# A change to a kernel

A Trainium2 kernel in raw Bass. Each change is traced through the code before it is run; then its result is given, and at the end why.

## The inputs

From the reference program:

~~~python
kernel_name = 'mk_flamingo_gated_d2_seqx_r4_3ed9f8'
~~~

The reference program's inputs, by name, type and shape:

~~~text
x: float32 [4, 512, 256]
ctx_1024: float32 [4, 1601, 256]
mask_1x1xSxS2_ik0: int32 [1, 1, 512, 1601]
g_xattn: float32 [2]
g_ffn: float32 [2]
L0_xattn_Wq: float32 [256, 1024]
L0_xattn_Wk: float32 [256, 1024]
L0_xattn_Wv: float32 [256, 1024]
L0_xattn_Wo: float32 [1024, 256]
L0_ffn_qw: float32 [256, 256]
L0_ffn_qb: float32 [256]
L0_ffn_kw: float32 [256, 64]
L0_ffn_kb: float32 [64]
L0_ffn_vw: float32 [256, 64]
L0_ffn_vb: float32 [64]
L0_ffn_ow: float32 [256, 256]
L0_ffn_ob: float32 [256]
L0_ffn_gate_w: float32 [256, 8]
L0_ffn_w1: float32 [8, 256, 512]
L0_ffn_w2: float32 [8, 512, 256]
L0_ffn_norm1_w: float32 [256]
L0_ffn_norm2_w: float32 [256]
L1_xattn_w_out: float32 [256, 256]
L1_xattn_b_out: float32 [256]
L1_ffn_W_qkv: float32 [256, 768]
L1_ffn_b_qkv: float32 [768]
L1_ffn_W_gate: float32 [256, 8]
L1_ffn_b_gate: float32 [8]
L1_ffn_W_experts: float32 [8, 256, 256]
L1_ffn_b_experts: float32 [8, 256]
~~~

## The kernel

This version passes the check below. Parts that the changes do not touch are left out, as marked.

~~~python
import math
import numpy as np
import concourse.bass as bass
from concourse import mybir
from contextlib import ExitStack
from itertools import product
B, S, D = 4, 512, 256
CTX = 1601
HEADS = 16
WIDE = 64
SLIM = 16
KV_HEADS = 4
EXPERTS, FFN = 8, 512
CAPACITY = int(1.25 * B * S * 2 / EXPERTS)
P = 128
BANK = 512
QT = S // P
FT = D // P
LN_EPS, RMS_EPS = 1e-5, 1e-6
MASKED = -1e20
GROUP = 4
PAD = P // GROUP
PAIRS = HEADS // 2
CTX_TILE = 124
CTX_TILES = [(k, min(CTX_TILE, CTX - k)) for k in range(0, CTX, CTX_TILE)]
CHUNK = 401
CTX_CHUNKS = [400 * c for c in range(4)]
MASKED_SECOND = CTX - 2 * CHUNK
SELF_TILES = [(k, P) for k in range(0, S, P)]
NKT = len(CTX_TILES)
GROUPS = HEADS // GROUP
RING = 3
SLOTTED = EXPERTS * CAPACITY
TOKENS = CAPACITY // P
HALF = CAPACITY // 2
HOP = 0.2
SLACK_1 = 0.1
SLACK_3 = 0.5
AHEAD = 0.5
# ... lines 40 to 48 left out
ALU, ACT, AX = mybir.AluOpType, mybir.ActivationFunctionType, mybir.AxisListType
C_IDENT, C_TIE, C_EARLIER, C_STRIP, C_SCATTER = 0, P, P + EXPERTS, 2 * P + EXPERTS, (2 + GROUPS) * P + EXPERTS
C_BASE = C_SCATTER + GROUP * SLIM
C_SPARE = C_BASE + EXPERTS
C_ALL = C_SPARE + QT
STRIP = np.array([PAD * h + 1 + d for h in range(GROUP) for d in range(SLIM)])
KV_MAJOR = np.array([[(GROUP * kv + j) * SLIM + d for kv in range(KV_HEADS) for d in range(SLIM)] for j in range(GROUPS)])
HEAD_MAJOR = np.arange(D).reshape(GROUPS, GROUP * SLIM)
def lay_out(inputs):
    def a(name):
        return np.asarray(inputs[name])
    def tiles(w):
        return np.ascontiguousarray(w.reshape(-1, P, w.shape[-1]).transpose(1, 0, 2))
    def in_strips(w, places):
        out = np.zeros((w.shape[0], len(places), P), w.dtype)
        for g, place in enumerate(places):
            out[:, g, STRIP] = w[:, place]
        return out.reshape(w.shape[0], -1)
    def padded(w, places):
        out = np.zeros((len(places), P, w.shape[-1]), w.dtype)
        for g, place in enumerate(places):
            out[g, STRIP - 1] = w[place]
        return np.ascontiguousarray(out.transpose(1, 0, 2))
# ... lines 72 to 84 left out
    ctx = a("ctx_1024")
    ctx_v = np.ones((B, GROUPS, CTX, GROUP, PAD), np.float32)
    ctx_v[..., :SLIM] = ctx.reshape(B, CTX, GROUPS, GROUP, SLIM).transpose(0, 2, 1, 3, 4)
    ctx_k = np.zeros((B, GROUPS, P, CTX), np.float32)
    ctx_k[:, :, ::PAD] = 1
    ctx_k[:, :, STRIP] = ctx.reshape(B, CTX, GROUPS, GROUP * SLIM).transpose(0, 2, 3, 1)
    kw, wqkv = a("L0_ffn_kw"), a("L1_ffn_W_qkv")
    alone = [np.arange(KV_HEADS * SLIM)]
    arrays = {
        "x": a("x"), "ctx_v": ctx_v.reshape(B, GROUPS, CTX, GROUP * PAD), "ctx_k": ctx_k,
        "ctxT": np.ascontiguousarray(ctx.transpose(0, 2, 1)),
        "maskQ": np.ascontiguousarray(mask), "maskT": np.ascontiguousarray(mask.T),
# ... lines 97 to 117 left out
    def __init__(self, count):
        self.free, self.turn = [()] * count, 0
    def take(self):
        i = self.turn % len(self.free)
        self.turn += 1
        return i
class Step:
    def __init__(self, pe=0.0, use=(), slots=0, needs=(), name=None, early=0.0, mark=None, late=0.0, gap=0.0):
        self.pe, self.use, self.slots, self.needs, self.name = pe, use, slots, needs, name
        self.early, self.mark, self.late, self.gap = early, mark, late, gap
class Pace:
    def __init__(self):
        self.pe = 0.0
        self.lane = {"ve": 0.0, "sc": 0.0, "po": 0.0}
        self.ring = [0.0] * RING
        self.done, self.picked = {}, []
    def start(self, step):
        if any(unit not in self.done for unit in step.needs):
            return None
        at = max([self.pe] + [self.done[unit] for unit in step.needs]) if step.pe else max(
            [0.0] + [self.done[unit] for unit in step.needs])
        if step.slots:
            at = max(at, sorted(self.ring)[0], sorted(self.ring)[step.slots - 1] - step.gap)
        return at
    def wish(self, step):
        at = self.start(step)
        if at is not None and step.slots and step.use:
            at = max(at, self.lane[step.use[0][0]] - step.pe - AHEAD)
        return at
# ... lines 147 to 151 left out
        last, marked = end, end
# ... lines 153 to 167 left out
    def __init__(self, items, each, lead=0.0):
        self.items, self.each, self.lead, self.done = items, each, lead, 0.0
        self.step = next(items, None)
    def take(self, pace):
        pace.accept(self.step)
        self.done += max(self.step.pe, 0.05)
        self.step = next(self.items, None)
    def progress(self):
        return self.done / self.each - self.lead
def weave(streams, pace, slack):
    while any(s.step for s in streams):
        ready = [(pace.wish(s.step), s) for s in streams if s.step]
        ready = [(at, s) for at, s in ready if at is not None]
        first = max(min(at for at, s in ready), pace.pe)
        min((s for at, s in ready if at <= first + slack), key=Stream.progress).take(pace)
COUNTS = {
# ... lines 184 to 199 left out
LANES = ("tensor", "scalar", "vector", "pool")
def counted(unit):
    t, s, v, p = COUNTS[unit[0]] if unit[0] in COUNTS else (0, 0, 0, 0)
    if unit[0] == "scorea" and unit[3] == 0:
        p = 0
    if unit[0] in ("kproj", "vproj") and unit[3] == 1:
        s = 2
    return t, s, v, p
def landing(unit):
    k = unit[0]
    if k in ("load_pair", "load_wo", "load_we", "load_up", "load_down", "load_rows", "store_rows"):
        return f"{k}{unit[-1] % 2}", 1
    if k in ("load_k", "load_v"):
        return f"{k}{unit[2] % 2}", {"load_k": 1, "load_v": 2}[k]
    if k in ("load_x", "gather"):
        return f"{k}{unit[1]}", {"load_x": 1, "gather": 2 * QT}[k]
    fixed = {"load_const": 3, "load_small": 10, "load_ctxT": 1, "mask_keys_in": 2, "mask_rows_in": 1, "load_gqa": 3,
             "clear": 3, "scatter": 2 * QT, "load_w4": 2, "store_x": 1}
    alike = {"mask_keys_in": "mask_in", "mask_rows_in": "mask_in"}
    return (alike.get(k, k), fixed[k]) if k in fixed else None
# ... lines 220 to 223 left out
        self.slot, self.slot_free = {}, {}
# ... lines 225 to 228 left out
        for unit in self.order:
# ... lines 230 to 247 left out
    def in_slot(unit, lane):
        i = pace.picked[0]
        plan.bank[unit], plan.bank_free[unit] = i, slot_free[i]
        slot_free[i] = ((lane, unit),)
        return unit
    def in_slots(unit, first, second):
        i, j = pace.picked
        plan.bank[unit], plan.bank_free[unit], plan.second_free[unit] = (i, j), slot_free[i], slot_free[j]
        slot_free[i], slot_free[j] = ((first, unit),), ((second, unit),)
        return unit
    def on(unit, *marks):
        plan.tile_free[unit] = tuple(marks)
        return unit
    def emit(*units):
        order.extend(units)
        return units[-1]
    def pair_at(b, p, n):
        at = b * PAIRS + p + n
        return (at // PAIRS, at % PAIRS) if 0 <= at < B * PAIRS else None
    def group_at(b, g, n):
        at = b * GROUPS + g + n
        return (at // GROUPS, at % GROUPS) if 0 <= at < B * GROUPS else None
    def each_batch(items):
        for b in range(B):
            yield from items(b)
# ... lines 273 to 315 left out
            def values_of(k):
                unit = on(("pva", b, p, k), *pv_left)
                expo_a.free[plan.slot["scorea", b, p, k]] = (("tensor", unit), ("pool", ("scorea", b, p, max(k, 1))))
                return unit
# ... lines 320 to 376 left out
        unit = emit(in_slot(("rowb", blk, b, g), "vector"))
# ... lines 378 to 407 left out
    def project_out(blk, b, *needs):
        yield Step(7.2 if blk != 4 else 2.2, (("ve", 2.3),), 1,
                   (("pvb", blk, b, GROUPS - 1, (NKT if blk == 3 else QT) - 1),) + needs, ("outb", blk, b))
        unit = emit(in_slot(("outb", blk, b), "vector"))
        free[f"outT{blk}"] = (("tensor", unit),)
    def norm_turned(blk, b, needs, *marks):
        yield Step(use=(("ve", 3.0),), needs=needs, name=("ln", blk, b), late=2.0)
        emit(on(("ln", blk, b), *marks))
        yield Step(2.0, (("sc", 1.05),), 1, (("ln", blk, b),), ("turn", blk, b))
        emit(on(in_slot(("turn", blk, b), "scalar"), *free[f"xnT{blk}"]))
# ... lines 418 to 443 left out
        unit = emit(in_slot(("ranks", b), "vector"))
# ... lines 445 to 449 left out
        def turned(e):
            for f in range(FT):
                yield Step(1.3, (("sc", 0.7),), 1, (), ("turn_e", e, f))
                unit = emit(on(in_slot(("turn_e", e, f), "scalar"), *xT_free[e % 2]))
                if f == 1 and e + 2 < EXPERTS:
                    emit(on(("load_rows", e + 2), ("tensor", unit)))
        def risen(e):
            for m in range(FFN // P):
                yield Step(2.2, (("sc", 0.75),), 1, (("turn_e", e, 1),), ("up", e, m))
                unit = emit(on(in_slot(("up", e, m), "scalar"), *hidden_free[e % 2]))
                if m == FFN // P - 1:
                    xT_free[e % 2] = (("tensor", unit),)
                    if e + 2 < EXPERTS:
                        emit(on(("load_up", e + 2), ("tensor", unit)))
        def fallen(e):
            for j in range(2):
                yield Step(5.2 if j == 0 else 3.5, (("ve", 0.8),), 1, (("up", e, FFN // P - 1),))
                unit = emit(on(in_slot(("down", e, j), "vector"), *out_free[e % 2]))
                if j:
                    hidden_free[e % 2] = (("tensor", unit),)
                    store = emit(on(("store_rows", e), ("vector", unit)))
                    out_free[e % 2] = (("dma", store),)
                    if e + 2 < EXPERTS:
                        emit(on(("load_down", e + 2), ("tensor", unit)))
# ... lines 474 to 488 left out
        unit = emit(("mask_keys",))
        emit(on(("mask_rows_in",), ("vector", unit)))
        yield Step(use=(("ve", 4.0),), needs=(unit,), name=("mask_rows",))
        unit = emit(("mask_rows",))
# ... lines 493 to 500 left out
    def load_keys(b, g):
        emit(on(("load_k", b, g), *k3_free[g % 2]), on(("load_v", b, g), *v3_free[g % 2]))
    def mixes():
        for b in range(B):
            yield Step(use=(("ve", 4.2),), needs=(("max3", 0, 0, b, 0, 0),) if b else (), name=("mix", b), late=3.0)
            emit(("mix", b))
            yield Step(use=(("ve", 6.5),), needs=(("mix", b),), name=("rms2", b), late=2.0)
            emit(("rms2", b))
        emit(on(("load_w4",), *mixed), *(on(("load_we", 0, j), *mixed) for j in range(2)))
# ... lines 510 to 523 left out
    def three_used(b):
        for g in range(GROUPS):
            two_on = group_at(b, g, 2)
            yield from slim_main(3, b, g)
            if two_on:
                load_keys(*two_on)
    def four_made(b):
        yield from project_out(3, b, *((("turn", 3, b + 1),) if b + 1 < B else ()))
        yield from norm_turned(4, b, (("outb", 3, b),) + ((("outb", 4, b - 1),) if b else ()))
        if b == 0:
            emit(on(("ones", 4), *free["v4"]))
        for g in range(GROUPS):
            before = group_at(b, g, -2)
            yield Step(3.5, (("sc", 1.2), ("ve", 0.85)), 1,
                       (("turn", 4, b),) + ((("scoreb", 4, *before, QT - 1),) if before else ()), ("projqk", b, g))
            emit(on(in_slot(("projqk", b, g), "scalar"), *k4_free[g % 2], *free["b4"]))
            yield from slim_maxima(4, b, g)
    def four_used(b):
        yield Step(3.5, (("ve", 1.2),), 1, (("turn", 4, b),), ("v4", b))
        emit(on(in_slot(("v4", b), "vector"), *free["v4"]))
        for g in range(GROUPS):
            yield from slim_main(4, b, g)
        yield from project_out(4, b, ("expert4", b, EXPERTS - 1))
        emit(("store_x", b))
# ... lines 548 to 551 left out
        unit = emit(on(in_slot(("turn_comb", b), "scalar"), *free["raw_b"]))
# ... lines 553 to 581 left out
    def __init__(self, engine):
        self.engine, self.passed = engine, {}
    def wait_ge(self, sem, value):
        if value > self.passed.get(sem.name, 0):
            self.passed[sem.name] = value
            self.engine.wait_ge(sem, value)
def blocks(tile):
    return tile[:, :].rearrange("p (b r) -> p b r", r=32)
def flamingo(nc, t, out):
# ... lines 591 to 593 left out
    with ctx:
        def sb(name, shape, dt=F32):
            return ctx.enter_context(nc.sbuf_tensor(name, shape, dt))
# ... lines 597 to 600 left out
        consts = sb("consts", [P, C_ALL])
        ident_b = sb("ident_b", [P, P], BF16)
        select_b = sb("select_b", [P, P], BF16)
        earlier_b = sb("earlier_b", [P, P], BF16)
        ones_b = sb("ones_b", [P, P], BF16)
# ... lines 606 to 644 left out
        ring_t = ctx.enter_context(nc.psum_tensor("ring", [P, RING, 2 * BANK], F32))
        pv_t = ctx.enter_context(nc.psum_tensor("pv", [P, 2, BANK], F32))
        pv_a, pv_b = pv_t[:, 0, :], pv_t[:, 1, :]
        def part(area, first, *dims):
            ap = area[:, first:first + math.prod(dims)]
            if len(dims) == 2:
                return ap.rearrange("p (a b) -> p a b", a=dims[0])
            return ap if len(dims) == 1 else ap.rearrange("p (a b c) -> p a b c", a=dims[0], b=dims[1])
        def half(area, first, *dims):
            ap = area[:, first:first + (math.prod(dims) + 1) // 2].bitcast(BF16)[:, 0:math.prod(dims)]
            return ap if len(dims) == 1 else ap.rearrange("p (a b) -> p a b", a=dims[0])
        xnT_a = part(wide, 0, FT, S)
        ctxT = part(wide, 1024, FT, CTX)
        keys_a = part(wide, 4226, 2, CTX)
        queries_a = part(wide, 7428, 2, S)
        keys_ab = half(wide, 8452, CTX + 1)
        queries_ab = half(wide, 9253, S)
        values_a = part(wide, 9509, 2, NKT, P)
# ... lines 663 to 665 left out
        w_pair = part(wide, 17445, 2, 3, D)
        wo_pair = part(wide, 18981, 2, D)
        neg_cols_a = half(wide, 19493, QT, P)
        neg_rows = half(wide, 19749, 2, S)
        w1_sb = part(wide, 0, 2, FT, FFN)
        w2_sb = part(wide, 2048, 2, FFN // P, D)
        rows_out = part(wide, 4096, 2, TOKENS * D)
        rows_in = part(wide, 6656, 2, TOKENS, D)
        rows_inT = part(wide, 9216, 2, FT, CAPACITY)
        hidden = part(wide, 11776, 2, FFN // P, CAPACITY)
        gathered = [part(wide, 6656 + 2048 * b, 2, QT, D) for b in range(B)]
        exps_34 = part(wide, 0, 4 * GROUP, S)
        wqkv_sb = part(wide, 8192, FT, 2 * GROUPS * P + D)
        we_sb = part(wide, 10752, EXPERTS // 2, FT, D)
        b_exp = wide[0:EXPERTS, 12800:12800 + D]
        kq_4 = part(wide, 13056, 4 * S)
        kq_4b = half(wide, 15104, 2 * S)
        v_4 = part(wide, 15616, QT, HEADS, PAD)
        xn_3 = part(wide, 19712, QT, D)
        xnT_2 = part(slim, 0, FT, S)
        kq_2 = part(slim, 1024, (GROUPS + 1) * S)
        kq_2b = half(slim, 3584, (GROUPS + 1) * S)
        v_2 = part(slim, 4864, QT, KV_HEADS, PAD)
        exps_2 = part(slim, 5376, 2 * GROUP, S)
        gqa_w = part(slim, 12032, FT, (GROUPS + 1) * P + KV_HEADS * SLIM)
        w_out2 = part(slim, 13440, GROUPS, D)
        xn_a = part(slim, 14464, QT, D)
        maskT_sb = half(slim, 0, NKT, S)
        maskQ_sb = half(slim, 3328, QT, CTX)
        mask_keys_i = slim[:, 6656:6656 + NKT * S].bitcast(I32).rearrange("p (k n) -> p k n", k=NKT)
        mask_rows_i = slim[:, 6656:6656 + QT * CTX].bitcast(I32).rearrange("p (q n) -> p q n", q=QT)
        kq_3 = part(slim, 6656, 2 * (CTX + S))
        v_3 = part(slim, 10882, 2, NKT, GROUP * PAD)
        kq_3b = half(slim, 14210, CTX + S)
        w_out3 = part(slim, 15488, GROUPS, D)
        xnT_3 = part(slim, 16512, FT, S)
        max_junk = half(slim, 18560, 2 * CHUNK)
        neg_cols = {2: part(slim, 11520, QT, P), 3: part(slim, 17536, QT, P), 4: part(slim, 18048, QT, P)}
        outT_b = {2: part(slim, 9472, GROUPS, S), 3: part(wide, 17664, GROUPS, S),
                  4: src[:, 1:3, :, :].rearrange("p a q n -> p (a q n)").rearrange("p (g n) -> p g n", g=GROUPS)}
        xn_of = {4: src[:, 0, :, :], 3: xn_3}
        xnT_of = {1: xnT_a, 2: xnT_2, 20: xnT_2, 3: xnT_3,
                  4: src[:, 3, :, :].rearrange("p q n -> p (q n)").rearrange("p (f n) -> p f n", f=FT)}
        raw_of, pv_of = {2: raw_b, 3: raw_a, 4: raw_b}, {2: pv_b, 3: pv_a, 4: pv_b}
        combT = raw_b[0:EXPERTS, :]
        padded = nc.dram_tensor("padded_x", [SLOTTED + 2 * B * S, D], F32, kind="Internal").ap()
        answers = nc.dram_tensor("expert_rows", [SLOTTED, D], F32, kind="Internal").ap()
        full, tail_rows = NKT - 1, CTX_TILES[-1][1]
        done = {"tensor": ctx.enter_context(nc.semaphore("tensor_done")),
                "scalar": ctx.enter_context(nc.semaphore("scalar_done")),
                "vector": ctx.enter_context(nc.semaphore("vector_done")),
                "pool": ctx.enter_context(nc.semaphore("pool_done"))}
        landed = {name: ctx.enter_context(nc.semaphore("landed_" + name)) for name in plan.landings}
        tensor_done, scalar_done, vector_done, pool_done = (done[n] for n in LANES)
        def at(lane, *unit):
            if lane.endswith("_first"):
                lane = lane[:-6]
                return done[lane], plan.begin[lane, unit] + 1
            if lane == "dma":
                name, value = plan.landed[unit]
                return landed[name], value
            return done[lane], plan.end[lane, unit]
        def key_rows(ap):
            return (ap[0:full * CTX_TILE].rearrange("(k p) n -> p k n", p=CTX_TILE), ap[full * CTX_TILE:CTX])
        def keys_place(blk, g):
            if blk == 3:
                return kq_3[:, (g % 2) * (CTX + S):(g % 2) * (CTX + S) + CTX]
            if blk == 2:
                return kq_2[:, GROUPS * S:(GROUPS + 1) * S]
            return kq_4[:, (g % 2) * 2 * S + S:(g % 2) * 2 * S + 2 * S]
        def queries_place(blk, g):
            if blk == 3:
                return kq_3[:, (g % 2) * (CTX + S) + CTX:(g % 2 + 1) * (CTX + S)]
            if blk == 2:
                return kq_2[:, g * S:(g + 1) * S]
            return kq_4[:, (g % 2) * 2 * S:(g % 2) * 2 * S + S]
        def keys_low(blk):
            return {2: kq_2b[:, GROUPS * S:(GROUPS + 1) * S], 3: kq_3b[:, 0:CTX], 4: kq_4b[:, S:2 * S]}[blk]
        def queries_low(blk, g):
            return {2: kq_2b[:, g * S:(g + 1) * S], 3: kq_3b[:, CTX:CTX + S], 4: kq_4b[:, 0:S]}[blk]
        def wide_view(ap):
            return ap.unsqueeze(2).to_broadcast([P, QT, EXPERTS])
        def row_view(ap):
            return ap.unsqueeze(1).to_broadcast([P, QT, D])
        def pair_weights(p):
            return w_pair[:, p % 2, :, :].rearrange("p a (f n) -> p a f n", f=FT)
        def tiles_of(blk):
            return CTX_TILES if blk == 3 else SELF_TILES
        def value_columns(blk, g, k, kn, h):
            if blk == 3:
                return v_3[0:kn, g % 2, k, h * PAD:(h + 1) * PAD]
            return v_2[0:kn, k, h, :] if blk == 2 else v_4[0:kn, k, GROUP * g + h, :]
        def exps_first(unit):
            return GROUP * (slot_of[unit] + (2 if unit[1] == 4 else 0))
        def exps_tile(blk, b, g, k, h):
            return (exps_2 if blk == 2 else exps_34)[:, exps_first(("scoreb", blk, b, g, k)) + h, :]
        def maxima_done(blk, b, g):
            return at("vector", "negb", b, g) if blk == 3 else at("vector", "maxb", blk, b, g, QT - 1, 1)
        def slot_tile(unit):
            return ring_t[:, bank_of[unit], :]
        def head_bank(unit, h):
            return ring_t[:, bank_of[unit][h // 2], (h % 2) * BANK:(h % 2 + 1) * BANK]
        block = ctx.enter_context(nc.Block())
        @block.sync
        def _(sp):
            past = Past(sp)
            for unit in order:
                kind, a = unit[0], unit[1:]
                how = landing(unit)
                if how is None or kind in ("scatter", "gather"):
                    continue
                done_sem = landed[how[0]]
                for lane, other in plan.tile_free.get(unit, ()):
                    past.wait_ge(*at(lane, *other))
                if kind == "load_const":
                    sp.dma_start(consts[:, :], t["consts"]).then_inc(done_sem, 16)
                    sp.dma_start(gates[:, 0:2], t["g_xattn"].partition_broadcast(P)).then_inc(done_sem, 16)
                    sp.dma_start(gates[:, 2:4], t["g_ffn"].partition_broadcast(P)).then_inc(done_sem, 16)
                elif kind == "load_small":
                    sp.dma_start(gate_w0[:, :, :], t["gate0"]).then_inc(done_sem, 16)
                    sp.dma_start(gate_w1[:, :, :], t["gate1"]).then_inc(done_sem, 16)
                    sp.dma_start(qk_bias[:, :], t["qk_bias"]).then_inc(done_sem, 16)
                    for row, whole in ((row_ob, t["L0_ffn_ob"]), (row_n1, t["L0_ffn_norm1_w"]),
                                     (row_n2, t["L0_ffn_norm2_w"]), (row_bo, t["L1_xattn_b_out"]),
                                     (row_vb, t["L0_ffn_vb"]), (row_v1, t["L1_ffn_b_qkv"][2 * D:3 * D]),
                                     (row_bg, t["L1_ffn_b_gate"])):
                        sp.dma_start(row, whole.partition_broadcast(P)).then_inc(done_sem, 16)
                elif kind == "load_x":
                    b, = a
                    sp.dma_start(x_all[:, b, :, :], t["x"][b].rearrange("(q p) n -> p q n", p=P)).then_inc(done_sem, 16)
                elif kind == "load_ctxT":
                    b, = a
                    sp.dma_start(ctxT, t["ctxT"][b].rearrange("(f p) n -> p f n", p=P)).then_inc(done_sem, 16)
                elif kind == "load_pair":
                    b, p = a
                    sp.dma_start(w_pair[:, p % 2, :, :], t["w_pair"][p]).then_inc(done_sem, 16)
                elif kind == "load_wo":
                    b, p = a
                    sp.dma_start(wo_pair[:, p % 2, :], t["L0_xattn_Wo"][p * P:(p + 1) * P, :]).then_inc(done_sem, 16)
                elif kind == "load_gqa":
                    sp.dma_start(gqa_w, t["gqa_w"]).then_inc(done_sem, 16)
# ... lines 807 to 836 left out
                elif kind == "load_k":
                    b, g = a
                    sp.dma_start(keys_place(3, g), t["ctx_k"][b][g]).then_inc(done_sem, 16)
                elif kind == "load_v":
                    b, g = a
# ... lines 842 to 847 left out
                elif kind == "load_we":
                    b, j = a
                    first, own = 2 * j, 2 * (j % 2)
                    sp.dma_start(we_sb[:, own:own + 2], t["we"][:, first:first + 2]).then_inc(done_sem, 16)
                elif kind == "store_x":
                    b, = a
                    past.wait_ge(*at("vector", "outb", 4, b))
                    sp.dma_start(out[b].rearrange("(q p) n -> p q n", p=P), x_all[:, b, :, :]).then_inc(done_sem, 16)
            past.wait_ge(*at("dma", "store_x", B - 1))
        @block.tensor
        def _(pe):
            past = Past(pe)
            past.wait_ge(*at("vector", "setup"))
            for unit in order:
                kind, a = unit[0], unit[1:]
                if kind not in COUNTS or not COUNTS[kind][0]:
                    continue
                slot = None
                if unit in bank_of:
                    for lane, other in plan.bank_free[unit]:
                        past.wait_ge(*at(lane, *other))
                    slot = slot_tile(unit) if kind != "scoreb" else None
                if kind == "turn":
                    blk, b = a
                    xn = xn_a if blk == 1 else xn_of[blk] if blk in xn_of else src[:, b, :, :]
                    source = ("rms1", b) if blk == 20 else ("ln", blk, b)
                    for q in range(QT):
                        past.wait_ge(vector_done, plan.end["vector", source] - QT + 1 + q)
                        for f in range(FT):
                            last = pe.transpose(slot[:, f * S + q * P:f * S + (q + 1) * P], xn[:, q, f * P:(f + 1) * P], ident)
                    last.then_inc(tensor_done, 1)
                elif kind == "kproj":
                    b, p, c = a
                    past.wait_ge(*at("dma", "load_pair", b, p))
                    past.wait_ge(*at("dma", "load_ctxT", b))
                    for j in range(2):
                        c0 = CTX_CHUNKS[2 * c + j]
                        place = slot[:, j * BANK:j * BANK + CHUNK]
                        pe.matmul(place, pair_weights(p)[:, 1, 0, :], ctxT[:, 0, c0:c0 + CHUNK], start=True, stop=False)
                        last = pe.matmul(place, pair_weights(p)[:, 1, 1, :], ctxT[:, 1, c0:c0 + CHUNK], start=False, stop=True)
                    last.then_inc(tensor_done, 1)
                elif kind == "qproj":
                    b, p = a
                    past.wait_ge(*at("scalar", "turn", 1, b))
                    past.wait_ge(*at("dma", "load_pair", b, p))
                    pe.matmul(slot[:, 0:S], pair_weights(p)[:, 0, 0, :], xnT_a[:, 0, :], start=True, stop=False)
                    pe.matmul(slot[:, 0:S], pair_weights(p)[:, 0, 1, :], xnT_a[:, 1, :],
                              start=False, stop=True).then_inc(tensor_done, 1)
                elif kind == "vproj":
                    b, p, j = a
                    for i, (k0, kn) in enumerate(CTX_TILES[8 * j:8 * j + 8]):
                        place = slot[0:kn, i * P:(i + 1) * P]
                        pe.matmul(place, ctxT[:, 0, k0:k0 + kn], pair_weights(p)[:, 2, 0, :], start=True, stop=False)
                        last = pe.matmul(place, ctxT[:, 1, k0:k0 + kn], pair_weights(p)[:, 2, 1, :], start=False, stop=True)
                    last.then_inc(tensor_done, 1)
                elif kind == "maxa":
                    b, p, q, c = a
                    c0 = CTX_CHUNKS[c]
                    past.wait_ge(*at("vector", "qproj", b, p))
                    for h in range(2):
                        own = slice(64 * h, 64 * h + 64)
                        last = pe.matmul(slot[:, h * BANK:h * BANK + CHUNK], queries_ab[own, q * P:(q + 1) * P],
                                         keys_ab[own, c0:c0 + CHUNK], start=True, stop=True)
                    last.then_inc(tensor_done, 1)
                elif kind == "rowa":
                    b, p = a
                    past.wait_ge(*at("vector", "nega", b, p))
                    for q in range(QT):
                        last = pe.matmul(slot[:, q * P:(q + 1) * P], neg_cols_a[:, q, :], ident_b[:, :], start=True, stop=True)
                    last.then_inc(tensor_done, 1)
                elif kind == "scorea":
                    b, p, k = a
                    k0, kn = CTX_TILES[k]
                    past.wait_ge(*at("scalar", "qproj", b, p))
                    past.wait_ge(*at("scalar", "rowa", b, p))
                    for h in range(2):
                        own = slice(64 * h, 64 * h + 64)
                        pe.matmul(slot[0:kn, h * BANK:(h + 1) * BANK], keys_a[own, p % 2, k0:k0 + kn], queries_a[own, p % 2, :],
                                  start=True, stop=False)
                    for h in range(2):
                        own = slice(64 * h, 64 * h + 64)
                        last = pe.matmul(slot[0:kn, h * BANK:(h + 1) * BANK], select_b[own, 0:kn], neg_rows[own, p % 2, :],
                                         start=False, stop=True)
                    last.then_inc(tensor_done, 1)
                elif kind == "pva":
                    b, p, k = a
                    kn = CTX_TILES[k][1]
                    past.wait_ge(*at("scalar", "vproj", b, p, 1))
                    for lane, other in plan.tile_free[unit]:
                        past.wait_ge(*at(lane, *other))
                    past.wait_ge(*at("scalar", "scorea", b, p, k))
                    for h in range(2):
                        last = pe.matmul(pv_a[64 * h:64 * h + 64, :], values_a[0:kn, p % 2, k, 64 * h:64 * h + 64],
                                         exps_a[0:kn, slot_of["scorea", b, p, k], h * S:(h + 1) * S], start=k == 0, stop=k == NKT - 1)
                    last.then_inc(tensor_done, 1)
                elif kind == "suma":
                    b, p = a
                    past.wait_ge(*at("pool", "scorea", b, p, NKT - 1))
                    for h in range(2):
                        last = pe.matmul(slot[64 * h:64 * h + 64, 0:S], ones_f[0:CTX_TILE, :], sums[0:CTX_TILE, h * S:(h + 1) * S],
                                         start=True, stop=True)
                    last.then_inc(tensor_done, 1)
                elif kind == "outa":
                    b, p = a
                    past.wait_ge(*at("vector", "suma", b, p))
                    past.wait_ge(*at("dma", "load_wo", b, p))
                    for q in range(QT):
                        last = pe.matmul(slot[:, q * D:(q + 1) * D], outT_a[:, q * P:(q + 1) * P],
                                         wo_pair[:, p % 2, :], start=True, stop=True)
                    last.then_inc(tensor_done, 1)
                elif kind in ("projq", "projk"):
                    b, j = a if kind == "projq" else (a[0], 2)
                    past.wait_ge(*at("dma", "load_gqa"))
                    past.wait_ge(*at("scalar", "turn", 2, b))
                    for i in range(2 if kind == "projq" else 1):
                        c0 = (2 * j + i) * P
                        place = slot[:, i * BANK:(i + 1) * BANK]
                        pe.matmul(place, gqa_w[:, 0, c0:c0 + P], xnT_2[:, 0, :], start=True, stop=False)
                        last = pe.matmul(place, gqa_w[:, 1, c0:c0 + P], xnT_2[:, 1, :], start=False, stop=True)
                    last.then_inc(tensor_done, 1)
                elif kind == "projqk":
                    b, g = a
                    past.wait_ge(*at("dma", "load_w4"))
                    past.wait_ge(*at("scalar", "turn", 4, b))
                    for i in range(2):
                        c0 = (i * GROUPS + g) * P
                        place = slot[:, i * BANK:(i + 1) * BANK]
                        pe.matmul(place, wqkv_sb[:, 0, c0:c0 + P], xnT_of[4][:, 0, :], start=True, stop=False)
                        last = pe.matmul(place, wqkv_sb[:, 1, c0:c0 + P], xnT_of[4][:, 1, :], start=False, stop=True)
                    last.then_inc(tensor_done, 1)
                elif kind == "v2":
                    b, = a
                    kv, c0 = KV_HEADS * SLIM, (GROUPS + 1) * P
                    for k in range(QT):
                        place = slot[:, k * kv:(k + 1) * kv]
                        pe.matmul(place, xnT_2[:, 0, k * P:(k + 1) * P], gqa_w[:, 0, c0:c0 + kv], start=True, stop=False)
                        last = pe.matmul(place, xnT_2[:, 1, k * P:(k + 1) * P], gqa_w[:, 1, c0:c0 + kv], start=False, stop=True)
                    last.then_inc(tensor_done, 1)
                elif kind == "v4":
                    b, = a
                    past.wait_ge(*at("dma", "load_w4"))
                    past.wait_ge(*at("scalar", "turn", 4, b))
                    c0 = 2 * GROUPS * P
                    for k in range(QT):
                        place = slot[:, k * D:(k + 1) * D]
                        pe.matmul(place, xnT_of[4][:, 0, k * P:(k + 1) * P], wqkv_sb[:, 0, c0:c0 + D], start=True, stop=False)
                        last = pe.matmul(place, xnT_of[4][:, 1, k * P:(k + 1) * P], wqkv_sb[:, 1, c0:c0 + D], start=False, stop=True)
                    last.then_inc(tensor_done, 1)
                elif kind == "strip":
                    b, g = a
                    past.wait_ge(*at("scalar", "turn", 3, b))
                    pe.matmul(slot[:, 0:S], consts[:, C_STRIP + g * P:C_STRIP + (g + 1) * P], xnT_3[:, g // 2, :],
                              start=True, stop=True).then_inc(tensor_done, 1)
                elif kind == "max3":
                    b, g, q, h, c = a
                    past.wait_ge(*at("pool", "cast_k", b, g))
                    past.wait_ge(*at("vector", "strip", b, g))
                    own = slice(PAD * h, PAD * h + PAD)
                    for j in range(2):
                        c0 = c * MASKED_SECOND + j * CHUNK
                        last = pe.matmul(slot[:, j * BANK:j * BANK + CHUNK], queries_low(3, g)[own, q * P:(q + 1) * P],
                                         keys_low(3)[own, c0:c0 + CHUNK], start=True, stop=True)
                    last.then_inc(tensor_done, 1)
                elif kind == "maxb":
                    blk, b, g, q, hp = a
                    if blk == 2:
                        past.wait_ge(*at("vector", "projk", b))
                        past.wait_ge(*at("vector", "projq", b, g // 2))
                    else:
                        past.wait_ge(*at("vector", "projqk", b, g))
                    for i in range(2):
                        own = slice(PAD * (2 * hp + i), PAD * (2 * hp + i + 1))
                        last = pe.matmul(slot[:, i * BANK:(i + 1) * BANK], queries_low(blk, g)[own, q * P:(q + 1) * P],
                                         keys_low(blk)[own, :], start=True, stop=True)
                    last.then_inc(tensor_done, 1)
                elif kind == "rowb":
                    blk, b, g = a
                    past.wait_ge(*maxima_done(blk, b, g))
                    for q in range(QT):
                        last = pe.transpose(slot[:, q * P:(q + 1) * P], neg_cols[blk][:, q, :], ident)
                    last.then_inc(tensor_done, 1)
                elif kind == "scoreb":
                    blk, b, g, k = a
                    k0, kn = tiles_of(blk)[k]
                    past.wait_ge(*at("vector", "rowb", blk, b, g))
                    if blk == 3:
                        past.wait_ge(*at("dma", "load_k", b, g))
                    else:
                        past.wait_ge(*(at("scalar", "projk", b) if blk == 2 else at("scalar", "projqk", b, g)))
                    if blk == 3:
                        past.wait_ge(*at("vector", "mask_rows"))
                        for h in range(2):
                            pe.matmul(head_bank(unit, h)[0:kn, :], ident_b[0:kn, 0:kn], maskT_sb[0:kn, k, :],
                                      start=True, stop=False)
                    for h in range(GROUP):
                        own = slice(PAD * h, PAD * h + PAD)
                        if h == 2:
                            for lane, other in plan.second_free[unit]:
                                past.wait_ge(*at(lane, *other))
                        last = pe.matmul(head_bank(unit, h)[0:kn, :], keys_place(blk, g)[own, k0:k0 + kn],
                                         queries_place(blk, g)[own, :], start=blk != 3 or h >= 2, stop=blk != 3 or h < 2)
                        if h == 1:
                            last.then_inc(tensor_done, 1)
                    if blk == 3:
                        for h in range(2, GROUP):
                            last = pe.matmul(head_bank(unit, h)[0:kn, :], ident_b[0:kn, 0:kn], maskT_sb[0:kn, k, :],
                                             start=False, stop=True)
                    last.then_inc(tensor_done, 1)
                elif kind == "pvb":
                    blk, b, g, k = a
                    kn = tiles_of(blk)[k][1]
                    if blk == 3:
                        past.wait_ge(*at("dma", "load_v", b, g))
                    else:
                        past.wait_ge(*at("vector", f"v{blk}", b))
                        past.wait_ge(*at("pool", "ones", blk))
                    for lane, other in plan.tile_free[unit]:
                        past.wait_ge(*at(lane, *other))
                    past.wait_ge(*at("scalar", "scoreb", blk, b, g, k))
                    for h in range(GROUP):
                        last = pe.matmul(pv_of[blk][PAD * h:PAD * h + PAD, :], value_columns(blk, g, k, kn, h),
                                         exps_tile(blk, b, g, k, h)[0:kn, :], start=k == 0, stop=k == len(tiles_of(blk)) - 1)
                    last.then_inc(tensor_done, 1)
                elif kind == "outb":
                    blk, b = a
                    past.wait_ge(*at("vector", "tailb", blk, b, GROUPS - 1))
                    past.wait_ge(*at("dma", "load_gqa"))
                    for q in range(QT):
                        for g in range(GROUPS):
                            if blk == 4:
                                c0 = q * D + g * GROUP * SLIM
                                last = pe.matmul(slot[:, c0:c0 + GROUP * SLIM], outT_b[blk][:, g, q * P:(q + 1) * P], scatter,
                                                 start=True, stop=True)
                            else:
                                last = pe.matmul(slot[:, q * D:(q + 1) * D], outT_b[blk][:, g, q * P:(q + 1) * P],
                                                 (w_out2 if blk == 2 else w_out3)[:, g, :], start=g == 0, stop=g == GROUPS - 1)
                    last.then_inc(tensor_done, 1)
                elif kind in ("gate2", "gate4"):
                    b, = a
                    past.wait_ge(*at("dma", "load_small"))
                    past.wait_ge(*at("scalar", "turn", 20 if kind == "gate2" else 4, b))
                    weights, xnT = (gate_w0, xnT_2) if kind == "gate2" else (gate_w1, xnT_of[4])
                    for q in range(QT):
                        place = slot[:, q * EXPERTS:(q + 1) * EXPERTS]
                        pe.matmul(place, xnT[:, 0, q * P:(q + 1) * P], weights[:, 0, :], start=True, stop=False)
                        last = pe.matmul(place, xnT[:, 1, q * P:(q + 1) * P], weights[:, 1, :], start=False, stop=True)
                    last.then_inc(tensor_done, 1)
                elif kind == "turn_e":
                    e, f = a
                    past.wait_ge(*at("dma", "load_rows", e))
                    for i in range(TOKENS):
                        last = pe.transpose(slot[:, i * P:(i + 1) * P], rows_in[:, e % 2, i, f * P:(f + 1) * P], ident)
                    last.then_inc(tensor_done, 1)
                elif kind == "up":
                    e, m = a
                    past.wait_ge(*at("dma", "load_up", e))
                    past.wait_ge(*at("scalar", "turn_e", e, 1))
                    for f in range(FT):
                        for i in range(2):
                            last = pe.matmul(slot[:, i * BANK:i * BANK + HALF], w1_sb[:, e % 2, f, m * P:(m + 1) * P],
                                             rows_inT[:, e % 2, f, i * HALF:(i + 1) * HALF], start=f == 0, stop=f == 1)
                    last.then_inc(tensor_done, 1)
                elif kind == "ranks":
                    b, = a
                    past.wait_ge(*at("vector", "gate2", b))
                    for q in range(QT):
                        ranks_q = slot[:, q * EXPERTS:(q + 1) * EXPERTS]
                        pe.matmul(ranks_q, earlier_b[:, :], chosen_b[:, q, :], start=True, stop=False)
                        for r in range(q):
                            pe.matmul(ranks_q, ones_b[:, :], chosen_b[:, r, :], start=False, stop=False)
                        last = pe.matmul(ranks_q, ones_b[:, :], before_b[:, :], start=False, stop=True)
                    last.then_inc(tensor_done, 1)
                elif kind == "down":
                    e, j = a
                    past.wait_ge(*at("dma", "load_down", e))
                    past.wait_ge(*at("scalar", "up", e, FFN // P - 1))
# ... lines 1124 to 1141 left out
                elif kind == "expert4":
                    b, e = a
                    past.wait_ge(*at("dma", "load_we", b, e // 2))
                    for q in range(QT):
                        place = slot[:, q * D:(q + 1) * D]
                        pe.matmul(place, xnT_of[4][:, 0, q * P:(q + 1) * P], we_sb[:, e % 4, 0, :], start=True, stop=False)
                        last = pe.matmul(place, xnT_of[4][:, 1, q * P:(q + 1) * P], we_sb[:, e % 4, 1, :], start=False, stop=True)
                    last.then_inc(tensor_done, 1)
        @block.scalar
        def _(sc):
            past = Past(sc)
            for unit in order:
# ... lines 1154 to 1180 left out
                elif kind == "kproj":
                    b, p, c = a
                    c0 = CTX_CHUNKS[2 * c]
                    for_two = slot.rearrange("p (c n) -> p c n", c=2)
                    sc.activation(keys_a[:, p % 2, c0:c0 + 800].rearrange("p (c n) -> p c n", c=2), for_two[:, :, 0:400],
                                  ACT.Copy).then_inc(scalar_done, 1)
                    if c:
                        sc.activation(keys_a[:, p % 2, CTX - 1:CTX], slot[:, BANK + 400:BANK + 401], ACT.Copy).then_inc(scalar_done, 1)
                elif kind == "qproj":
                    b, p = a
                    sc.activation(queries_a[:, p % 2, :], slot[:, 0:S], ACT.Copy).then_inc(scalar_done, 1)
                elif kind == "vproj":
                    b, p, j = a
# ... lines 1194 to 1201 left out
                elif kind == "rowa":
                    b, p = a
                    sc.activation(neg_rows[:, p % 2, :], slot[:, 0:S], ACT.Copy).then_inc(scalar_done, 1)
                elif kind == "scorea":
                    b, p, k = a
                    kn = CTX_TILES[k][1]
                    sc.activation(exps_a[0:kn, slot_of[unit], :], slot[0:kn, :], ACT.Exp,
                                  scale=WIDE ** -0.5).then_inc(scalar_done, 1)
                elif kind == "scoreb":
                    blk, b, g, k = a
                    kn, first = tiles_of(blk)[k][1], exps_first(unit)
                    for i in range(2):
                        past.wait_ge(*at(("tensor_first", "tensor")[i], *unit))
                        sc.activation((exps_2 if blk == 2 else exps_34)[0:kn, first + 2 * i:first + 2 * i + 2, :].rearrange("p h n -> p (h n)"),
                                      ring_t[0:kn, bank_of[unit][i], :], ACT.Exp,
                                      scale=D ** -0.5 if blk == 3 else SLIM ** -0.5).then_inc(scalar_done, 1)
                elif kind == "taila":
# ... lines 1219 to 1225 left out
                elif kind in ("projq", "projk"):
                    b, j = a if kind == "projq" else (a[0], 2)
                    past.wait_ge(*at("dma", "load_small"))
                    for i in range(2 if kind == "projq" else 1):
                        col = 2 * j + i
                        sc.activation(kq_2[:, col * S:(col + 1) * S], slot[:, i * BANK:(i + 1) * BANK], ACT.Identity,
                                      bias=qk_bias[:, col:col + 1]).then_inc(scalar_done, 1)
                elif kind == "projqk":
                    b, g = a
                    for i, place in enumerate((queries_place(4, g), keys_place(4, g))):
                        col = GROUPS + 1 + i * GROUPS + g
                        sc.activation(place, slot[:, i * BANK:(i + 1) * BANK], ACT.Identity,
                                      bias=qk_bias[:, col:col + 1]).then_inc(scalar_done, 1)
                elif kind == "strip":
# ... lines 1240 to 1255 left out
        def _(po):
            past = Past(po)
            alone = 0
            for unit in order:
# ... lines 1260 to 1280 left out
                if kind == "setup":
# ... lines 1282 to 1287 left out
                    po.memset(src[:, :, :, :], 0.0).then_inc(pool_done, 1)
                    po.memset(select_b[:, :], 0.0).then_inc(pool_done, 1)
                    past.wait_ge(pool_done, plan.end["pool", unit] - 2)
                    po.memset(select_b[0:1, :], 1.0).then_inc(pool_done, 1)
                    past.wait_ge(pool_done, plan.end["pool", unit] - 1)
                    po.memset(select_b[WIDE:WIDE + 1, :], 1.0).then_inc(pool_done, 1)
                    alone = plan.end["pool", unit]
                elif kind == "scorea":
                    b, p, k = a
                    kn = CTX_TILES[k][1]
                    past.wait_ge(pool_done, alone)
                    past.wait_ge(*at("scalar", *unit))
                    view = exps_a[0:kn, slot_of[unit], :]
                    if k == 1:
                        for lane, other in plan.sums_free[unit]:
                            past.wait_ge(*at(lane, *other))
                        first = exps_a[0:kn, slot_of["scorea", b, p, 0], :]
                        po.tensor_tensor(sums[0:kn, :], first, view, ALU.add).then_inc(pool_done, 1)
                    else:
                        past.wait_ge(*at("pool", "scorea", b, p, k - 1))
                        po.tensor_tensor(sums[0:kn, :], sums[0:kn, :], view, ALU.add).then_inc(pool_done, 1)
                elif kind == "ones":
                    blk, = a
# ... lines 1311 to 1315 left out
                elif kind == "cast_k":
# ... lines 1317 to 1320 left out
                    past.wait_ge(pool_done, plan.begin["pool", unit])
                    po.tensor_copy(keys_low(3), keys_place(3, g)).then_inc(pool_done, 1)
                    alone = plan.end["pool", unit]
        @block.vector
        def _(ve):
            past = Past(ve)
            junk_used = 0
            def after(count):
                past.wait_ge(vector_done, count)
# ... lines 1330 to 1351 left out
            def root_input(n, src, scale, eps):
                after(n)
                ve.tensor_scalar(rstd[:, :], src, scale, eps, ALU.mult, ALU.add).then_inc(vector_done, 1)
                after(n + 1)
                ve.reciprocal(rstd[:, :], rstd[:, :]).then_inc(vector_done, 1)
            def square_sums(n, xn_b):
                after(n)
                for q in range(QT):
                    half = (q % 2) * D
                    if q == 2:
                        after(n + 2)
                    ve.tensor_tensor_reduce(out=rest[:, half:half + D], in0=xn_b[:, q, :], in1=xn_b[:, q, :], scale=1.0,
                                            scalar=0.0, op0=ALU.mult, op1=ALU.add,
                                            accum_out=rstd[:, q:q + 1]).then_inc(vector_done, 1)
            for unit in order:
# ... lines 1367 to 1371 left out
                if kind == "setup":
                    past.wait_ge(*at("dma", "load_const"))
                    past.wait_ge(*at("pool", "setup"))
                    past.wait_ge(*at("scalar", "setup"))
                    ve.tensor_copy(ident_b[:, :], ident).then_inc(vector_done, 1)
                    ve.tensor_copy(earlier_b[:, :], consts[:, C_EARLIER:C_STRIP]).then_inc(vector_done, 1)
                elif kind == "mask_keys":
                    past.wait_ge(*at("dma", "mask_keys_in"))
                    ve.tensor_scalar(maskT_sb[0:CTX_TILE, 0:full, :], mask_keys_i[0:CTX_TILE, 0:full, :], 0.0, MASKED,
                                     ALU.is_equal, ALU.mult).then_inc(vector_done, 1)
                    ve.tensor_scalar(maskT_sb[0:tail_rows, full, :], mask_keys_i[0:tail_rows, full, :], 0.0, MASKED,
                                     ALU.is_equal, ALU.mult).then_inc(vector_done, 1)
                elif kind == "mask_rows":
# ... lines 1385 to 1404 left out
                elif kind == "kproj":
# ... lines 1406 to 1409 left out
                    c0, cn = (0, 800) if c == 0 else (800, 801)
                    ve.tensor_copy(keys_ab[:, c0:c0 + cn], keys_a[:, p % 2, c0:c0 + cn]).then_inc(vector_done, 1)
                elif kind == "qproj":
                    b, p = a
                    past.wait_ge(*at("scalar", *unit))
                    for lane, other in plan.tile_free[unit]:
                        past.wait_ge(*at(lane, *other))
                    ve.tensor_copy(queries_ab, queries_a[:, p % 2, :]).then_inc(vector_done, 1)
                elif kind == "maxa":
                    b, p, q, c = a
# ... lines 1420 to 1476 left out
                elif kind == "projqk":
# ... lines 1478 to 1482 left out
                    past.wait_ge(*at("scalar", *unit))
                    ve.tensor_copy(keys_low(4), keys_place(4, g)).then_inc(vector_done, 1)
                elif kind == "suma":
                    b, p = a
# ... lines 1487 to 1695 left out
def kernel(**inputs):
    import concourse.bacc as bacc
    from concourse.bass_utils import run_bass_kernel_spmd
    nc = bacc.Bacc("TRN2", target_bir_lowering=False, num_devices=1)
    arrays = {"in_" + n: v for n, v in lay_out(inputs).items()}
    t = {n[3:]: nc.dram_tensor(n, v.shape, mybir.dt.from_np(v.dtype), kind="ExternalInput").ap()
         for n, v in arrays.items()}
    out = nc.dram_tensor("out_x", (B, S, D), F32, kind="ExternalOutput").ap()
    flamingo(nc, t, out)
    r = run_bass_kernel_spmd(nc, [arrays], core_ids=[0])
    return r.results[0]["out_x"]
~~~

## The check

Each version is built for the chip and then run in the instruction-level simulator with its race detector on. The run must end, and the outputs must be finite and agree with the reference within bounds. A version can fail by a data race, a semaphore race, a deadlock, NaN or inf, wrong values, a read of memory that it has not written, or a refusal by the build. The simulator fills memory that was never written with NaN and refuses most reads of bytes that still belong to an earlier tile. The race detector takes semaphore waits and drains, with what follows from them, as order. Queue order serves between TensorE's matmuls and transposes, except in the row-tile case below; on another engine it does not order a compute instruction's write after an earlier compute instruction's read, whatever the distance. It also counts as data races, when nothing orders them, two engines on one PSUM bank and 32-partition quadrant, reads included; two matmuls from different row tiles of one tiling mode into one bank and quadrant; and two Pool instructions in which different Q7 cores both read or both write the same 16 partitions, the cores being counted from each operand's start partition. A wait on an engine's compute instruction covers its earlier compute instructions. Most reads of SBUF or PSUM bytes last written under another tensor's name are refused, padding included.

## Change 1, to the kernel above

~~~diff
--- before.py
+++ after.py
@@ -926,7 +926,7 @@
                                   start=True, stop=False)
                     for h in range(2):
                         own = slice(64 * h, 64 * h + 64)
-                        last = pe.matmul(slot[0:kn, h * BANK:(h + 1) * BANK], select_b[own, 0:kn], neg_rows[own, p % 2, :],
+                        last = pe.matmul(slot[:, h * BANK:(h + 1) * BANK], select_b[own, :], neg_rows[own, p % 2, :],
                                          start=False, stop=True)
                     last.then_inc(tensor_done, 1)
                 elif kind == "pva":
@@ -1037,7 +1037,7 @@
                     if blk == 3:
                         past.wait_ge(*at("vector", "mask_rows"))
                         for h in range(2):
-                            pe.matmul(head_bank(unit, h)[0:kn, :], ident_b[0:kn, 0:kn], maskT_sb[0:kn, k, :],
+                            pe.matmul(head_bank(unit, h), ident_b[0:kn, :], maskT_sb[0:kn, k, :],
                                       start=True, stop=False)
                     for h in range(GROUP):
                         own = slice(PAD * h, PAD * h + PAD)
@@ -1050,7 +1050,7 @@
                             last.then_inc(tensor_done, 1)
                     if blk == 3:
                         for h in range(2, GROUP):
-                            last = pe.matmul(head_bank(unit, h)[0:kn, :], ident_b[0:kn, 0:kn], maskT_sb[0:kn, k, :],
+                            last = pe.matmul(head_bank(unit, h), ident_b[0:kn, :], maskT_sb[0:kn, k, :],
                                              start=False, stop=True)
                     last.then_inc(tensor_done, 1)
                 elif kind == "pvb":
~~~

### Trace

1. The hunks, in order.
- `scorea`, second matmul: output `slot[0:kn, bank h]` becomes `slot[:, bank h]`, and the stationary operand `select_b[own, 0:kn]` becomes `select_b[own, :]`; still `start=False, stop=True`.
- `scoreb`, blk 3, h = 0, 1: the opening mask matmul writes all 128 rows of `head_bank(unit, h)` from `ident_b[0:kn, :]`; `start=True`.
- `scoreb`, blk 3, h = 2, 3: the closing mask matmul is widened the same way; `start=False, stop=True`.
No semaphore, slot choice or count changes.

2. Sizes. CTX = 1601 gives twelve tiles of 124 and a tail of 1601 - 1488 = 113, so NKT = 13. The new rows are 124..127 for k = 0..11 and 113..127 for k = 12. All lie in quadrant 3 (96..127), which the narrower outputs already touched. Each output is 512 fp32 = 2048 bytes, one bank.

3. Operand legality. `scorea`: stationary [64, 128] bf16, moving `neg_rows[own, p % 2, :]` [64, 512] bf16, output [128, 512]. `scoreb`: stationary [kn, 128], moving `maskT_sb[0:kn, k, :]` [kn, 512], output [128, 512]. Contraction sizes agree and the output stays within 128 partitions. Legal.

4. Are the new stationary columns written? Pool setup runs `po.memset(select_b[:, :], 0.0)`, then sets rows 0 and 64 to 1.0 over all 128 columns. Vector setup waits for Pool setup and copies all of `ident_b`. TensorE begins with `past.wait_ge(*at("vector", "setup"))`. Columns 124..127 and 113..127 therefore exist and are ordered.

5. Do useful rows change? Output row r depends only on stationary column r. Rows 0..kn-1 use the same columns as before, so each receives the same product. For h = 0, 1 in `scoreb`, rows kn..127 receive zeros from off-diagonal identity entries, and the key matmul then adds only into rows 0:kn. The first matmul opens the bank and covers everything after it. Closed.

6. The order is reversed in `scorea` and in `scoreb` h = 2, 3: the opener with `start=True` names rows 0:kn, and the widened closer has `start=False`. What happens in rows kn..127? The Trainium skill's PSUM page says `first_mm` clears bits for the bank over whole written quadrants, here all four. It also says a matmul sets its columns' bits for all 32 partitions of those quadrants without touching inactive data. On silicon the closer then adds to whatever rows kn..127 held; with bits kept per element it would overwrite there.

7. Can that content be unwritten? For the first scores of batch 0, `turn` covers 128 rows by 1024 columns of one ring slot. `kproj` and `maxa` cover 401 columns per bank, and `vproj` covers only kn rows. Columns 401..511 of a bank at rows 124..127 may be unwritten in another slot. The emission order is in omitted `wide_main` and `wide_prep`, so this stays possible. In that case the sum there is NaN if the quadrant bit is followed.

8. Does anything read those rows? `scorea` on ScalarE reads `slot[0:kn, :]` and writes `exps_a[0:kn, ...]`; Pool and `pva` use `0:kn`. `scoreb` on ScalarE reads `ring_t[0:kn, bank_of[unit][i], :]`, and `pvb` takes `exps_tile(...)[0:kn, :]`. For k = 12 the limit is 113 in each. Leftovers are not consumed by these readers, and later users of the slot open with `start=True` or transposes over the rows they read, as printed for `kproj`, `maxa`, `rowa`, `suma`, `outa`.

9. Races on the added rows. Both `scorea` matmuls follow the `bank_free` waits. For `scoreb`, the first slot is guarded by `bank_free`, and h = 2, 3 follow the `second_free` waits. Those reader marks cover the whole slot. ScalarE starts on the first half after `tensor_first`, attached at h = 1; the closing mask matmuls write only h = 2, 3, in the second ring slot. No shared bank.

10. Row tiles. `scorea` h = 0 and h = 1 use different 64-row tiles but separate banks. In `scoreb` each head owns its bank; the mask keeps K = 124 or 113 and the key matmul keeps K = 32. Widening output columns moves no row tile.

11. Weighing. Values in the used rows, waits and banks are unchanged. The riskiest access is the `start=False` closer on rows kn..127, which may accumulate onto never-written PSUM. For results it closes on ScalarE's `slot[0:kn, :]` and `ring_t[0:kn, ...]`. Whether the accumulation itself counts as a refused read is the remaining risk; a NaN there would otherwise stay unread. The forecast is a pass with real doubt.

Verdict before the run: it passes the check (chance of passing: 60 in 100).

### Result

The version read memory that it had not written, or went out of bounds.

~~~text
RuntimeError: Attempt to read data for psum tensor ring (id: 1) accessed memory that's partially uninitialized
~~~

## Trying a fix

Steps 6 and 7 found it: in tensor `ring` the narrow opener leaves rows `kn..127` unwritten but sets their quadrant's bits, and the widened `start=False` matmul reads them. `scorea` and `scoreb` h = 2, 3 both need the wide matmul first, since `keys_a` ends before 1488 + 128.

~~~diff
--- before.py
+++ after.py
@@ -923,9 +923,9 @@
                     for h in range(2):
                         own = slice(64 * h, 64 * h + 64)
-                        pe.matmul(slot[0:kn, h * BANK:(h + 1) * BANK], keys_a[own, p % 2, k0:k0 + kn], queries_a[own, p % 2, :],
+                        pe.matmul(slot[:, h * BANK:(h + 1) * BANK], select_b[own, :], neg_rows[own, p % 2, :],
                                   start=True, stop=False)
                     for h in range(2):
                         own = slice(64 * h, 64 * h + 64)
-                        last = pe.matmul(slot[:, h * BANK:(h + 1) * BANK], select_b[own, :], neg_rows[own, p % 2, :],
+                        last = pe.matmul(slot[0:kn, h * BANK:(h + 1) * BANK], keys_a[own, p % 2, k0:k0 + kn], queries_a[own, p % 2, :],
                                          start=False, stop=True)
                     last.then_inc(tensor_done, 1)
@@ -1045,12 +1045,12 @@
                             for lane, other in plan.second_free[unit]:
                                 past.wait_ge(*at(lane, *other))
+                            if blk == 3:
+                                for j in range(2, GROUP):
+                                    pe.matmul(head_bank(unit, j), ident_b[0:kn, :], maskT_sb[0:kn, k, :],
+                                              start=True, stop=False)
                         last = pe.matmul(head_bank(unit, h)[0:kn, :], keys_place(blk, g)[own, k0:k0 + kn],
-                                         queries_place(blk, g)[own, :], start=blk != 3 or h >= 2, stop=blk != 3 or h < 2)
+                                         queries_place(blk, g)[own, :], start=blk != 3, stop=True)
                         if h == 1:
                             last.then_inc(tensor_done, 1)
-                    if blk == 3:
-                        for h in range(2, GROUP):
-                            last = pe.matmul(head_bank(unit, h), ident_b[0:kn, :], maskT_sb[0:kn, k, :],
-                                             start=False, stop=True)
                     last.then_inc(tensor_done, 1)
                 elif kind == "pvb":
~~~

Each bank now opens with a `start=True` matmul over all 128 rows, so the later `start=False` matmul, over `0:kn` only, adds onto data written in its own group. The second slot's masks still follow the `second_free` waits, and `tensor_done` still gets two increments per `scoreb`. Row tiles pair as in the h = 0, 1 half. The sums keep their two terms. A fault hidden behind the first is the remaining risk, and it looks small. Chance of passing: 90 in 100.

The patched version passed the check.

The pass confirms that opening with the wide matmul cures the fault; which unit failed stays unshown, the two edited places were not tested apart, and the patched version was not run on a chip. All three widenings stay and no wait is added. "both need the wide matmul first, since `keys_a` ends" holds for `scorea` only: `scoreb` in block 3 reads `kq_3`, where the queries follow the keys, so its opener could be widened instead, by a slice of `kq_3` itself, as `keys_place` ends at CTX.

## Why change 1 failed

By the Trainium skill's PSUM page, a matmul sets its columns' bits on all 32 partitions of each quadrant it writes, and one without `first_mm` adds where a bit is set. Before the change, opener and closer both named `0:kn`, so every row added to had been opened.

On a chip (not run) the extra rows would hold stale sums, but the readers printed take only `0:kn`, and later openers overwrite. Only the checker objects.

The trace in hindsight. Step 6 had the right mechanism. Step 7 is right that unwritten bytes stay possible, with the emission order left out; the run does not show which columns were unwritten. The fault is in the weighing of step 11. Of the uses that step 7 lists, only `turn` fills rows 124..127 across both banks of a slot, so the risk was large. Step 11 says "For results it closes on ScalarE's `slot[0:kn, :]`" and leaves the accumulation itself as a remaining risk. The forecast of a pass thus leans on the absence of a reader, though the check refuses "a read of memory that it has not written", and the accumulation is itself a read. That much was visible before the run; whether the bytes were unwritten depended on the omitted emission order.

Steps 2 to 5 and 8 to 10 hold.

To carry over. When an accumulating matmul's output is widened in partitions, check that the group's `start=True` matmul covers the same partitions: within a touched quadrant the extra rows are added to, so they are read, even if nobody uses the result.
